# Start-up loads of x and the first V weight half: fp32 staging through SP DMAs, casts split between the Scalar and Vector engines, with the early schedule rearranged to match

A Trainium2 kernel in raw Bass for eight cores, reviewed for correctness before it was run.

## The reference

~~~python
import numpy as np
import jax
import jax.numpy as jnp
def _softmax(x, axis=-1):
    return jax.nn.softmax(x, axis=axis)
def _gelu(x):
    return jax.nn.gelu(x, approximate=True)
def _silu(x):
    return jax.nn.silu(x)
def _sigmoid(x):
    return jax.nn.sigmoid(x)
def _layernorm(x, axis=-1, eps=1e-5):
    m = jnp.mean(x, axis=axis, keepdims=True)
    v = jnp.var(x, axis=axis, keepdims=True)
    return (x - m) / jnp.sqrt(v + eps)
def _scatter_add(tgt, idx, src, axis=0):
    return tgt.at[idx].add(src)
def _segment_sum(src, seg, n):
    return jax.ops.segment_sum(src, seg, n)
kernel_name = 'mk_seq_postln_d1_jaxref_1024_54949a'
def setup_inputs(seed: int = 0):
    np.random.seed(seed)
    _w = jnp.asarray
    def _L0_attn_setup():
        import jax, jax.numpy as jnp
        import numpy as np
        DT = 1.0
        N_HEAD = 16
        key = jax.random.key(seed)
        ks = jax.random.split(key, 10)
        B, T, D = (2, 2048, 1024)
        s = 1.0 / np.sqrt(D)
        return {'x': jax.random.normal(ks[0], (B, T, D), dtype=jnp.float32), 'Wq': jax.random.uniform(ks[1], (D, D), jnp.float32, -s, s), 'bq': jnp.zeros((D,), jnp.float32), 'Wk': jax.random.uniform(ks[2], (D, D), jnp.float32, -s, s), 'bk': jnp.zeros((D,), jnp.float32), 'Wv': jax.random.uniform(ks[3], (D, D), jnp.float32, -s, s), 'bv': jnp.zeros((D,), jnp.float32), 'Wo': jax.random.uniform(ks[4], (D, D), jnp.float32, -s, s), 'bo': jnp.zeros((D,), jnp.float32), 'alpha': jnp.float32(0.01)}
    _L0_attn_in = _L0_attn_setup()
    def _L0_ffn_setup():
        import jax, jax.numpy as jnp
        import numpy as np
        BLOCK = 16
        _GRID = jnp.array([0.0, 0.5, 1.0, 1.5, 2.0, 3.0, 4.0, 6.0], dtype=jnp.float32)
        _MID = jnp.array([0.25, 0.75, 1.25, 1.75, 2.5, 3.5, 5.0], dtype=jnp.float32)
        def fp4_quant_dequant(x):
            shape = x.shape
            xb = x.reshape(shape[:-1] + (shape[-1] // BLOCK, BLOCK))
            scale = jnp.max(jnp.abs(xb), axis=-1, keepdims=True) / 6.0
            scale = jnp.maximum(scale, jnp.float32(1e-12))
            xn = xb / scale
            idx = jnp.searchsorted(_MID, jnp.abs(xn))
            q = _GRID[idx] * jnp.sign(xn) * scale
            return q.reshape(shape)
        def fp4_linear(x, w):
            xq = fp4_quant_dequant(x)
            wq = fp4_quant_dequant(w)
            return jnp.einsum('bsk,nk->bsn', xq, wq)
        key = jax.random.key(seed)
        k1, k2, k3, k4 = jax.random.split(key, 4)
        H, I = (1024, 2816)
        x = jax.random.normal(k1, (4, 4096, H), dtype=jnp.float32)
        w_gate = jax.random.normal(k2, (I, H), dtype=jnp.float32) * 0.02
        w_up = jax.random.normal(k3, (I, H), dtype=jnp.float32) * 0.02
        w_down = jax.random.normal(k4, (H, I), dtype=jnp.float32) * 0.02
        return {'x': x, 'w_gate': w_gate, 'w_up': w_up, 'w_down': w_down}
    _L0_ffn_in = _L0_ffn_setup()
    _d = {
        "L0_attn_x": _L0_attn_in["x"],
        "L0_attn_Wq": _L0_attn_in["Wq"],
        "L0_attn_bq": _L0_attn_in["bq"],
        "L0_attn_Wk": _L0_attn_in["Wk"],
        "L0_attn_bk": _L0_attn_in["bk"],
        "L0_attn_Wv": _L0_attn_in["Wv"],
        "L0_attn_bv": _L0_attn_in["bv"],
        "L0_attn_Wo": _L0_attn_in["Wo"],
        "L0_attn_bo": _L0_attn_in["bo"],
        "L0_attn_alpha": _L0_attn_in["alpha"],
        "L0_ffn_w_gate": _L0_ffn_in["w_gate"],
        "L0_ffn_w_up": _L0_ffn_in["w_up"],
        "L0_ffn_w_down": _L0_ffn_in["w_down"],
    }
    _x0 = _d["L0_attn_x"]
    _d["L0_attn_x"] = jax.random.normal(jax.random.fold_in(jax.random.key(seed), 1), (8, 2048, 1024), dtype=_x0.dtype)
    del _x0
    return _d
def reference(L0_attn_x, L0_attn_Wq, L0_attn_bq, L0_attn_Wk, L0_attn_bk, L0_attn_Wv, L0_attn_bv, L0_attn_Wo, L0_attn_bo, L0_attn_alpha, L0_ffn_w_gate, L0_ffn_w_up, L0_ffn_w_down):
    def _L0_attn_ref(x, Wq, bq, Wk, bk, Wv, bv, Wo, bo, alpha):
        import jax, jax.numpy as jnp
        import numpy as np
        DT = 1.0
        N_HEAD = 16
        B, T, D = x.shape
        H = N_HEAD
        hd = D // H
        scale = hd ** (-0.5)
        q = (x @ Wq.T + bq).reshape(B, T, H, hd)
        k = (x @ Wk.T + bk).reshape(B, T, H, hd)
        v = (x @ Wv.T + bv).reshape(B, T, H, hd)
        scores = jnp.einsum('bqhd,bkhd->bhqk', q, k) * scale
        idx = jnp.arange(T)
        lag = jnp.abs(idx[:, None] - idx[None, :]).astype(jnp.float32)
        decay = jnp.exp(-alpha * lag * DT)
        scores = scores * decay
        attn = jax.nn.softmax(scores, axis=-1)
        out = jnp.einsum('bhqk,bkhd->bqhd', attn, v).reshape(B, T, D)
        return out @ Wo.T + bo
    def _L0_ffn_ref(x, w_gate, w_up, w_down):
        import jax, jax.numpy as jnp
        import numpy as np
        BLOCK = 16
        _GRID = jnp.array([0.0, 0.5, 1.0, 1.5, 2.0, 3.0, 4.0, 6.0], dtype=jnp.float32)
        _MID = jnp.array([0.25, 0.75, 1.25, 1.75, 2.5, 3.5, 5.0], dtype=jnp.float32)
        def fp4_quant_dequant(x):
            shape = x.shape
            xb = x.reshape(shape[:-1] + (shape[-1] // BLOCK, BLOCK))
            scale = jnp.max(jnp.abs(xb), axis=-1, keepdims=True) / 6.0
            scale = jnp.maximum(scale, jnp.float32(1e-12))
            xn = xb / scale
            idx = jnp.searchsorted(_MID, jnp.abs(xn))
            q = _GRID[idx] * jnp.sign(xn) * scale
            return q.reshape(shape)
        def fp4_linear(x, w):
            xq = fp4_quant_dequant(x)
            wq = fp4_quant_dequant(w)
            return jnp.einsum('bsk,nk->bsn', xq, wq)
        gate = fp4_linear(x, w_gate)
        y = fp4_linear(x, w_up)
        h = jax.nn.silu(gate) * y
        return fp4_linear(h, w_down)
    x = L0_attn_x
    x = _layernorm(x + _L0_attn_ref(x, L0_attn_Wq, L0_attn_bq, L0_attn_Wk, L0_attn_bk, L0_attn_Wv, L0_attn_bv, L0_attn_Wo, L0_attn_bo, L0_attn_alpha), axis=-1)
    x = _layernorm(x + _L0_ffn_ref(x, L0_ffn_w_gate, L0_ffn_w_up, L0_ffn_w_down), axis=-1)
    return x
~~~

## The kernel before

This version passed the check below.

Parts that the change does not touch are left out, as marked.

~~~python
import numpy as np
import concourse.bass as bass
import concourse.mybir as mybir
from concourse.bass_utils import run_bass_kernel_spmd
from contextlib import ExitStack
F32 = mybir.dt.float32
BF16 = mybir.dt.bfloat16
U16 = mybir.dt.uint16
AF = mybir.ActivationFunctionType
ALU = mybir.AluOpType
AX = mybir.AxisListType
T = 2048
D = 1024
NP = 8
NTT = T // 128
NCT = D // 128
QC = 512
NQC = T // QC
I_FF = 2816
HF = I_FF // 2
NIT = I_FF // 128
EPS = 1e-5
S_MUL = 2.0 ** 63 / 6.0
S_MIN = 1e-12 * 2.0 ** 63
X_MUL = (1.0 - 2.0 ** -24) * 2.0 ** -63
Q_MUL = 2.0 ** 63
class Sem:
    def __init__(self, nc, es, name):
        self.h = es.enter_context(nc.semaphore(name))
# ... lines 30 to 36 left out
class Prog:
    ENGS = ("tensor", "vector", "scalar", "gpsimd", "sync")
    def __init__(self):
        self.ops = {e: [] for e in self.ENGS}
        self.own = {}
        self.seq = 0
    def op(self, eng, at, fn, waits=(), sem=None, k=1, signal=True):
        self.seq += 1
        if sem is None and signal:
# ... lines 46 to 48 left out
        for t in waits:
            assert (t.at, t.seq) < (at, self.seq), (eng, t.at, at)
        self.ops[eng].append((at, self.seq, fn, waits, sem, k, tok))
        return tok
    def finish(self):
# ... lines 54 to 59 left out
    def emit(self, eng, e):
        done = {}
        for (_, _, fn, waits, sem, k, _) in self.ops[eng]:
            need = {}
            for t in waits:
# ... lines 65 to 73 left out
def build_program():
    nc = bass.Bass("TRN2", target_bir_lowering=False)
    dram = lambda n, s, dt=F32, kind="ExternalInput": nc.dram_tensor(n, s, dt, kind=kind).ap()
# ... lines 77 to 96 left out
    wds_d = dram("wd_scr", [8, 128, I_FF], BF16, "Internal")
    den_d = dram("den_scr", [2, 2 * QC], F32, "Internal")
    rec_d = dram("rec_scr", [2, 2 * QC], F32, "Internal")
    p = Prog()
    es = ExitStack()
    with es:
        for e, n in (("tensor", "sT"), ("vector", "sV"), ("scalar", "sA"), ("gpsimd", "sG")):
            p.own[e] = Sem(nc, es, n)
        sem = lambda n: Sem(nc, es, n)
        sems = lambda n, k: [Sem(nc, es, f"{n}{i}") for i in range(k)]
        BASE = 16384
        KB = 1024
        def sb(name, cols, dt, off):
            size = cols * (4 if dt == F32 else 2)
            assert off % 32 == 0 and BASE + off + size <= 229344, (name, off, size)
            return nc.alloc_sbuf_tensor_at(name, [128, cols], dt, offset=BASE + off).ap()
        O_C = 0
        O_X = 17 * KB
        O_AT = O_X + 32 * KB
        O_R1 = O_AT + 32 * KB
        O_R2 = O_R1 + 44 * KB
        O_EV = O_R2 + 48 * KB
        O_QZ = O_EV + 10 * KB
# ... lines 120 to 125 left out
        one33 = sb("one33", 128, BF16, O_C + 640)
        bo33 = sb("bo33", D, BF16, O_C + 1 * KB)
        bvb = sb("bvb", D, F32, O_C + 5 * KB)
        tab = sb("tab", 1944, F32, O_C + 9 * KB)
        xT = sb("xTs", NCT * T, BF16, O_X).rearrange("p (q c t) -> p q c t", q=NQC, t=QC)
        attnT = sb("attnT", NP * T, BF16, O_AT).rearrange("p (c t) -> p c t", t=T)
        wqk = [[sb(f"wqk{s}{w}", NCT * 128, BF16, O_R1 + (2 * s + w) * 2 * KB)
                .rearrange("p (c m) -> p c m", m=128) for w in range(2)] for s in range(2)]
        wvs = sb("wvs", NCT * 512, BF16, O_R1 + 8 * KB).rearrange("p (c m) -> p c m", m=512)
        VW = NTT * 4 * 144
        Vt = [sb("V0", VW, BF16, O_R1 + 16 * KB), sb("V1", VW, BF16, O_R2)]
        VV = [v.rearrange("p (k n d) -> p k n d", n=4, d=144) for v in Vt]
        KT = [sb("KT0", T, BF16, O_R1 + 34 * KB), sb("KT1", T, BF16, O_R2 + 18 * KB)]
        QR = [[sb(f"Q{i}{n}", QC, BF16, o + n * KB) for n in range(4)]
              for i, o in enumerate((O_R2 + 22 * KB, O_R2 + 26 * KB, O_R1 + 38 * KB))]
        PTR = 5
        PT = [sb(f"PT{i}", 2 * QC, BF16, O_R2 + (30 + 2 * i) * KB) for i in range(PTR)]
        SD = [sb(f"SD{i}", 2 * QC, F32, O_R2 + (40 + 4 * i) * KB) for i in range(2)]
        AVs = [[sb(f"AV{h}{i}", QC, F32, O_EV + (4 * i + 2 * h) * KB) for h in range(2)]
               for i in range(2)]
        recD = sb("recD", QC, F32, O_EV + 8 * KB)
        cD = sb("cD", 8, F32, O_C + 192)
        cR = sb("cR", 8, F32, O_C + 224)
        wst = [sb(f"wst{i}", HF, F32, O_QZ + 5632 * i) for i in range(2)]
        wqo = [sb(f"wqo{i}", HF, BF16, O_QZ + 11264 + 2816 * i) for i in range(2)]
        wtr = [sb(f"wtr{i}", HF, BF16, O_QZ + 16896 + 2816 * i) for i in range(2)]
        qr = sb("qr", 88, F32, O_QZ + 22528)
        qs = sb("qs", 88, F32, O_QZ + 22880)
        ring = [sb(f"ring{i}", D, F32, O_X + 4 * KB * i) for i in range(4)]
        wo = sb("wos", NCT * D, BF16, O_X + 16 * KB).rearrange("p (c d) -> p c d", d=D)
        wdT = sb("wdT", NIT * D, BF16, O_X + 20 * KB).rearrange(
            "p (q i d) -> p q i d", i=NIT, d=128)
        wgT = sb("wgT", NIT * D, BF16, O_R1).rearrange("p (n c i) -> p n c i", c=NCT, i=128)
        wuT = sb("wuT", NIT * D, BF16, O_R1 + 44 * KB).rearrange(
            "p (n c i) -> p n c i", c=NCT, i=128)
        O_Z = O_R1 + 88 * KB
        x1qT = [sb(f"x1qT{i}", D, BF16, O_Z + 2 * KB * i).rearrange(
            "p (c t) -> p c t", t=128) for i in range(2)]
        hb = [sb(f"hb{i}", HF, F32, O_Z + 4 * KB + 5632 * i) for i in range(3)]
        hq = [sb(f"hq{i}", HF, BF16, O_Z + 20992 + 2816 * i) for i in range(2)]
        hqT = [sb(f"hqT{i}", I_FF, BF16, O_Z + 26624 + 5632 * i).rearrange(
            "p (i t) -> p i t", t=128) for i in range(2)]
        wrow = [sb(f"wrow{i}", D, F32, O_QZ + 4 * KB * i) for i in range(5)] + ring
        W_SLOT = [5, 6, 7, 8] + [(0, 1, 2, 3, 4, 5)[k % 6] for k in range(NTT - 4)]
        assert O_QZ == O_Z + 14 * KB
        stat2 = sb("stat2", 64, F32, O_C + 3 * KB)
        sg = [sb(f"sg{i}", QC, F32, O_C + 5 * KB + 2 * KB * i) for i in range(2)]
        x1q = [sb(f"x1q{i}", D, BF16, O_C + 9 * KB + 2 * KB * i) for i in range(2)]
        junk = sb("junk", D, BF16, O_C + 13 * KB)
        fr = sb("fr", 88, F32, O_C + 15 * KB)
        fs = sb("fs", 88, F32, O_C + 15 * KB + 384)
        ps = es.enter_context(nc.psum_tensor("ps", [128, 4096], F32)).ap()
# ... lines 178 to 182 left out
        TE, DV, AC, PO, SP = "tensor", "vector", "scalar", "gpsimd", "sync"
        op = p.op
        def quant_chain(src, xn, o, F, r, s):
            nb = F // 16
            blk = lambda a: a.rearrange("p (b k) -> p b k", k=16)
# ... lines 188 to 191 left out
            k = F / 1024.0
            return [
                (1.22 * k, lambda e: e.tensor_reduce(
                    out=r, in_=blk(src), axis=AX.X, op=ALU.max, apply_absolute_value=True)),
                (0.22, lambda e: e.tensor_scalar(
                    out=s, in0=r, scalar1=S_MUL, scalar2=S_MIN, op0=ALU.mult, op1=ALU.max)),
                (0.56 * k, lambda e: e.reciprocal(out=r, in_=s)),
                (1.23 * k, lambda e: e.scalar_tensor_tensor(
                    out=blk(xn), in0=blk(src), scalar=X_MUL, in1=bc(r),
                    op0=ALU.mult, op1=ALU.mult)),
                (0.69 * k, lambda e: e.tensor_scalar(
                    out=u, in0=hi, scalar1=32.0, scalar2=None, op0=ALU.add)),
                (0.43 * k, lambda e: e.tensor_scalar(
                    out=u, in0=u, scalar1=0xFFC0, scalar2=None, op0=ALU.bitwise_and)),
                (1.23 * k, lambda e: e.scalar_tensor_tensor(
                    out=blk(o), in0=blk(o), scalar=Q_MUL, in1=bc(s),
                    op0=ALU.mult, op1=ALU.mult)),
            ]
        d_x = sems("dX", 4)
        d_w = sems("dW", 2)
        d_v = sem("dWV")
        t_x, t_w, t_v = {}, {}, {}
        def load_x(c, a):
            t_x[c] = op(PO, a, lambda e: e.dma_start(
                out=xT[:, c], in_=xT_h[c].rearrange("p (c t) -> p c t", t=QC)),
                sem=d_x[c], k=16)
        def load_qk(hp, a, free):
            s = hp % 2
            for w, h in ((0, wq_h), (1, wk_h)):
                t_w[hp] = op(PO, a, lambda e, w=w, h=h: e.dma_start(
                    out=wqk[s][w], in_=h[hp].rearrange("p (c m) -> p c m", m=128)),
                    [free], sem=d_w[s], k=16)
        def load_v(g, a, free):
            t_v[g] = op(PO, a, lambda e: e.dma_start(
                out=wvs, in_=wv_h[g].rearrange("p (c m) -> p c m", m=512)),
                [free], sem=d_v, k=16)
        load_qk(0, -104, None)
        load_x(0, -103)
        load_v(0, -102, None)
        load_x(1, -101)
        load_x(2, -100)
        load_x(3, -99)
        load_qk(1, -98, None)
        d_c = sem("dC")
        for dst, src in ((bqs, bq_h), (bks, bk_h), (aneg, al_h)):
            t_c = op(SP, -100, lambda e, dst=dst, src=src: e.dma_start(out=dst, in_=src),
                     sem=d_c, k=16)
        bof = sb("bof", D, F32, O_R2 + 40 * KB)
        boh = sb("boh", D, F32, O_R2 + 44 * KB)
        d_b = sem("dB")
        t_b = op(SP, -96, lambda e: e.dma_start(out=bvb, in_=bv_h), [t_x[0]], sem=d_b, k=16)
        d_o = sem("dO")
        for r0 in (0, 32):
            t_o = op(SP, -96, lambda e, r0=r0: e.dma_start(
                out=bof[r0:r0 + 1, :], in_=bo_h), [t_x[0]], sem=d_o, k=16)
        iota = lambda c0, pat, base, cm: op(
            PO, -97, lambda e: e.iota(out=tab[:, c0[0]:c0[1]], pattern=pat, base=base,
                                      channel_multiplier=cm,
                                      allow_small_or_imprecise_dtypes=True))
        iota((0, 384), [[1, 384]], -128, -1)
        iota((384, 896), [[1, 512]], 0, 0)
        iota((896, 1408), [[-1, 512]], 511, 0)
        iota((1408, 1664), [[-1, 256]], 255, 0)
        iota((1664, 1920), [[1, 256]], 0, 0)
        iota((1920, 1932), [[128, 12]], 128, -1)
        op(PO, -97, lambda e: e.memset(nhalf, -0.5))
        t_i = iota((1932, 1944), [[128, 12]], 1, 1)
        for v in Vt:
            t_one = op(DV, -95.5, lambda e, v=v: e.memset(
                v.rearrange("p (k d) -> p k d", d=72)[:, :, 64:72], 1.0))
        op(DV, -95.5, lambda e: e.memset(one33, 1.0))
        op(DV, -95.5, lambda e: e.tensor_scalar(
            out=bq8, in0=bqs, scalar1=0.125, scalar2=None, op0=ALU.mult), [t_c])
        t1 = op(DV, -95.5, lambda e: e.tensor_scalar(
            out=aneg, in0=aneg, scalar1=-1.0, scalar2=None, op0=ALU.mult), [t_c])
        t2 = op(DV, -95.5, lambda e: e.scalar_tensor_tensor(
            out=tab, in0=tab, scalar=-1.0, in1=tab, op0=ALU.mult, op1=ALU.max), [t_i])
        t3 = op(AC, -95, lambda e: e.activation(
            out=tab, in_=tab, func=AF.Exp, scale=aneg[:, 0:1]), [t1, t2])
        t_tab = op(DV, -94, lambda e: e.tensor_scalar(
            out=tab[:, 384:1920], in0=tab[:, 384:1920], scalar1=0.125, scalar2=None,
            op0=ALU.mult), [t3])
        toep = tab[:, 0:384]
        strB = tab[:, 384:896]
        strA = tab[:, 896:1408]
        strM = tab[:, 1408:1920]
        sclB = tab[:, 1920:1932]
        sclA = tab[:, 1932:1944]
        b0 = op(DV, -94.0, lambda e: e.memset(bo33[0:64, :], 0.0))
        b1 = op(DV, -93.8, lambda e: e.tensor_copy(out=bo33[0:1, :], in_=bof[0:1, :]),
                [b0, t_o])
        b2 = op(DV, -93.7, lambda e: e.tensor_copy(out=bo33[32:33, :], in_=bof[32:33, :]),
                [b1])
        b3 = op(DV, -93.6, lambda e: e.tensor_copy(out=boh[32:33, :], in_=bo33[32:33, :]), [b2])
        t_bo = op(DV, -93.5, lambda e: e.tensor_tensor(
            out=bo33[32:33, :], in0=bof[32:33, :], in1=boh[32:33, :], op=ALU.subtract), [b3])
        units = [(hp, qc) for hp in range(NP) for qc in range(NQC)]
        NU = len(units)
        def at(u, j):
            return 16 * u + j
        steps = {}
        for u, (hp, qc) in enumerate(units):
            di = [4 * qc + i for i in range(4)]
            nd = [("N", k) for k in range(NTT) if k not in di]
            steps[u] = (nd[0:3] + [("F", di[0], di[1])] + nd[3:6] + [("D", di[0], di[1])]
                        + nd[6:9] + [("F", di[2], di[3])] + nd[9:12] + [("D", di[2], di[3])])
        BUF = [(j - (j > 7)) % 2 for j in range(16)]
        durs = []
        def dv(a, dur, fn, waits):
            durs.append((a, dur))
            return op(DV, a, fn, waits)
        first_jobs = []
        for c in range(NQC):
            if c < 2:
                first_jobs.append(("Q", 0, c))
            first_jobs.append(("K", 0, c))
            first_jobs += [("V", 0, t) for t in range(4 * c, 4 * c + 4)]
        first_jobs.append(("Q", 0, 2))
        jobs = {u: [] for u in range(NU)}
        jobs[0] = [("K", 1, 0), ("K", 1, 1)]
        jobs[1] = [("Q", 0, 3), ("K", 1, 2)]
        jobs[2] = [("Q", 1, 0), ("K", 1, 3)]
        jobs[3] = [("Q", 1, 1)]
        vj = [("V", 1, t) for t in range(NTT)]
        for u in range(NU - 2):
            if u < 16:
                jobs[u] += vj[:1]
                vj = vj[1:]
            if u < 4:
                continue
            if u // 4 + 1 < NP:
                jobs[u].append(("K", u // 4 + 1, u % 4))
            jobs[u].append(("Q", (u + 2) // 4, (u + 2) % 4))
        free_tok = [[], []]
        free_at = [-1e9, -1e9]
        bank = lambda i: ps[:, 512 * i:512 * (i + 1)]
        bfree = {i: ([], -1e9) for i in range(6)}
        PB, DB = 4, 5
        last_at = [-90.0]
        q_tok, k_tok, v_tok = {}, {}, {}
        q_last = {}
        proj_last = {}
        s_tok = {}
        slot_last = {}
        av_last = {}
        sd_exp = [None, None]
        sd_n = [0]
        sd_list, exp_put = [], set()
        def put_proj(job, keys, bi=PB):
            kind, a_, b_ = job
            ft, fa = bfree[bi]
            pt = bank(bi)
            if kind == "V":
                g, tt = a_, b_
                need = [t_x[tt // 4], t_v[g]]
            else:
                hp, c = a_, b_
                need = [t_x[c], t_w[hp]]
            tok = None
            kk = fa + 0.02
            for i in range(NCT):
                kk = max(kk, keys[i])
                if kind == "V":
                    fn = lambda e, i=i: e.matmul(
                        out=pt, lhsT=xT[:, tt // 4, i, (tt % 4) * 128:(tt % 4 + 1) * 128],
                        rhs=wvs[:, i, :], start=(i == 0), stop=(i == NCT - 1))
                else:
                    w = wqk[hp % 2][0 if kind == "Q" else 1]
                    fn = lambda e, i=i, w=w: e.matmul(
                        out=pt, lhsT=w[:, i, :], rhs=xT[:, c, i, :],
                        start=(i == 0), stop=(i == NCT - 1))
                last = i == NCT - 1
                tok = op(TE, kk, fn, ft + need if i == 0 else [], signal=last)
            ke = kk + 0.1
            if kind == "V":
                f = dv(ke, 0.69, lambda e: e.tensor_tensor(
                    out=VV[g][:, tt].rearrange("p n (h d) -> p n h d", d=72)[:, :, :, 0:64],
                    in0=pt.rearrange("p (n h d) -> p n h d", n=4, h=2),
                    in1=bvb[:, g * 512:(g + 1) * 512].rearrange("p (n h d) -> p n h d", n=4, h=2),
                    op=ALU.add), [tok, t_b])
                v_tok[(g, tt)] = f
            elif kind == "K":
                f = dv(ke, 0.75, lambda e: e.tensor_scalar(
                    out=KT[hp % 2][:, c * 512:(c + 1) * 512], in0=pt,
                    scalar1=bks[:, hp:hp + 1], scalar2=None, op0=ALU.add),
                    [tok, t_c, slot_last.get(hp - 2)])
                k_tok[(hp, c)] = f
            else:
                if bi == PB:
                    ke += 2.2
                qs_ = QR[(4 * hp + c) % 3]
                old = q_last.get(4 * hp + c - 3)
                f = op(AC, ke, lambda e: e.activation(
                    out=qs_[0], in_=pt, func=AF.Identity,
                    bias=bq8[:, hp:hp + 1], scale=0.125), [tok, t_tab, old])
                q_tok[(hp, c, 0)] = f
                for n, ok, st in ((3, True, strM), (1, c > 0, strB), (2, c < 3, strA)):
                    if ok:
                        ke += 0.05
                        f = dv(ke, 0.75, lambda e, n=n, st=st: e.scalar_tensor_tensor(
                            out=qs_[n], in0=pt, scalar=bqs[:, hp:hp + 1], in1=st,
                            op0=ALU.add, op1=ALU.mult), [f, old])
                        q_tok[(hp, c, n)] = f
            bfree[bi] = ([f], ke)
            proj_last["all"] = tok
            if kind == "Q" and c == 3 and hp + 2 < NP:
                load_qk(hp + 2, ke + 0.1, tok)
            if kind == "V" and g == 0 and tt == NTT - 1:
                load_v(1, ke + 0.1, tok)
        def score(u, kt, half, n, q0, q1, out, a, need, signal):
            hp, r0 = units[u][0], 64 * half
            return op(TE, a, lambda e: e.matmul(
                out=out, lhsT=KT[hp % 2][r0:r0 + 64, kt * 128:(kt + 1) * 128],
                rhs=QR[u % 3][n][r0:r0 + 64, q0:q1], start=True, stop=True,
                tile_position=(r0, 0)), need, signal=signal)
        def put_score(u, j, nominal):
            hp, qc = units[u]
            st = steps[u][j]
            buf = BUF[j]
            pt = sc_ps[buf]
            if st[0] == "N":
                n = 1 if st[1] < 4 * qc else 2
            else:
                n = 3
            need = free_tok[buf] + [q_tok[(hp, qc, n)]] + [k_tok[(hp, k // 4)] for k in st[1:]]
            need_d = []
            b = j // 4
# ... lines 419 to 436 left out
            else:
                q0 = 256 if j == 3 else 0
                for i, k in enumerate(st[1:]):
                    for half in range(2):
                        c0 = 512 * half + 256 * i
# ... lines 442 to 445 left out
            if j % 4 == 1:
# ... lines 447 to 450 left out
                f = dv(km, 0.69, lambda e: e.tensor_tensor(
# ... lines 452 to 454 left out
                    in1=toep[:, x0:x0 + 256].unsqueeze(1).broadcast_to([128, 2, 256]),
                    op=ALU.mult), [tok, t_tab, old, t_bo if u == 0 else None])
                bfree[DB] = ([f], km)
                s_tok[(u, 8 * n + 7)] = (f, km)
# ... lines 459 to 467 left out
        def put_exp(u, j):
            hp, qc = units[u]
            st = steps[u][j]
            exp_put.add((u, j))
            tok, a0 = s_tok[(u, j)]
            k0 = max(ex_last[0] + 0.02, at(u, j) + 1.0, a0 + 0.05)
            ri = pt_n[0] % PTR
# ... lines 475 to 477 left out
            ex_last[0] = k0
            need = [tok, pt_free[ri], t_tab]
            if st[0] == "D":
                f = op(AC, k0, lambda e: e.activation(
                    out=PT[ri], in_=SD[j // 8], func=AF.Exp), need)
                sd_exp[j // 8] = f
            else:
                src = sc_ps[BUF[j]]
                if st[0] == "N":
                    m = 4 * qc - st[1] - 1 if st[1] < 4 * qc else st[1] - 4 * qc - 4
                    scl = (sclB if st[1] < 4 * qc else sclA)[:, m:m + 1]
                    f = op(AC, k0, lambda e: e.activation(
                        out=PT[ri], in_=src, func=AF.Exp, scale=scl), need)
                else:
                    for i in range(2):
                        m = 1 - i if j == 3 else i
                        scl = (sclB if j == 3 else sclA)[:, m:m + 1]
                        part = lambda t, i=i: t.rearrange("p (h q) -> p h q", h=2)[
                            :, :, 256 * i:256 * i + 256]
                        f = op(AC, k0, lambda e, scl=scl, part=part: e.activation(
                            out=part(PT[ri]), in_=part(src), func=AF.Exp, scale=scl),
                            need if i == 0 else [], signal=i == 1)
                free_tok[BUF[j]], free_at[BUF[j]] = [f], k0
            g = hp // 4
            first, last = j == 0, j == 15
            need = [f] + [v_tok[(g, k)] for k in st[1:]] + [t_one if u == 0 and first else None]
            ka = max([k0 + (1.5 if first else 0.5), av_at[0] + 0.02]
                     + [t.at + 0.02 for t in need if t is not None])
            if first and u > 0:
                need = need + evac[u - 1]
                ka = max([ka] + [t.at + 0.02 for t in evac[u - 1]])
            if st[0] == "N":
                prods = [(h, st[1], 512 * h, 0, 512) for h in range(2)]
            else:
                q0 = 256 if j in (3, 15) else 0
                prods = [(h, k, 512 * h + 256 * i if st[0] == "F" else 256 * h + 512 * i, q0, 256)
                         for i, k in enumerate(st[1:]) for h in range(2)]
            for i, (h, k, c0, q0, w) in enumerate(prods):
                tok = op(TE, ka, lambda e, h=h, k=k, c0=c0, q0=q0, w=w: e.matmul(
                    out=ps_ab[h][:, q0:q0 + w], lhsT=VV[g][:, k, hp % 4, 8 * h:8 * h + 128],
                    rhs=PT[ri][:, c0:c0 + w], start=first, stop=j > 12,
                    skip_group_check=True), need if i == 0 else [], signal=i == len(prods) - 1)
            av_at[0] = ka
            pt_free[ri] = tok
            av_last[hp] = tok
            if last:
                put_norm(u, ka, tok)
        d_n1 = sem("dN1")
        d_n2 = sem("dN2")
        d_n3 = sem("dN3")
        d_n4 = sem("dN4")
        recip = [None]
        def put_norm(u, ka, av):
            hp, qc = units[u]
            s = u % 2
            ev = []
            for half in range(2):
                ev.append(dv(ka + 0.1 + 0.01 * half, 0.68, lambda e, half=half: e.tensor_copy(
                    out=AVs[s][half], in_=ps_ab[half]), [av, norm.get(u - 2)]))
            evac[u] = ev
            for half, row in enumerate((64, 56)):
                t1 = op(PO, ka + 0.5, lambda e, half=half, row=row: e.dma_start(
                    out=den_d[s:s + 1, half * QC:(half + 1) * QC],
                    in_=AVs[s][half][row:row + 1, :]), ev, sem=d_n1, k=16)
            t2 = op(PO, ka + 0.6, lambda e: e.dma_start(
                out=cD, in_=den_d[s].rearrange("(p j) -> p j", j=8)), [t1, recip[0]],
                sem=d_n2, k=16)
            t3 = dv(ka + 5.5, 0.15, lambda e: e.reciprocal(out=cR, in_=cD), [t2, rec_st[0]])
            recip[0] = t3
            t4 = op(PO, ka + 5.6, lambda e: e.dma_start(
                out=rec_d[s].rearrange("(p j) -> p j", j=8), in_=cR), [t3], sem=d_n3, k=16)
            rec_st[0] = t4
            for half in range(2):
                t5 = op(PO, ka + 5.7, lambda e, half=half: e.dma_start(
                    out=recD[64 * half:64 * half + 64, :],
                    in_=rec_d[s:s + 1, half * QC:(half + 1) * QC].broadcast_to([64, QC])),
                    [t4, norm.get(u - 1)], sem=d_n4, k=16)
            km = ka + 14.0 if u < NU - 1 else ka + 14.0 + 9.0
            for half in range(2):
                lo = slice(64 * half, 64 * half + 64)
                norm[u] = dv(km + 0.1 * half, 0.68, lambda e, half=half, lo=lo: e.tensor_tensor(
                    out=attnT[lo, hp, qc * QC:(qc + 1) * QC], in0=AVs[s][half][lo, :],
                    in1=recD[lo, :], op=ALU.mult), [t5])
        rec_st = [None]
        for i, job in enumerate(first_jobs):
            put_proj(job, [-48.0 + 2.0 * i] * 8, bi=(4, 5, 0, 1, 2, 3)[i % 6])
        for i in range(2):
            free_tok[i] = bfree[2 * i][0] + bfree[2 * i + 1][0]
            free_at[i] = max(bfree[2 * i][1], bfree[2 * i + 1][1])
        exps = [(u, j) for u in range(NU) for j in range(16)]
        xi = 0
        def drain(cond):
            nonlocal xi
            while cond():
                put_exp(*exps[xi])
                xi += 1
        seq = []
        for u in range(NU):
            for j in range(16):
                if steps[u][j][0] != "D":
                    seq.append((at(u, j) - 0.98, "S", u, j))
            n = len(jobs[u])
            for i, job in enumerate(jobs[u]):
                b_ = at(u, 4 * (i * 4 // n) + 0.6)
                seq.append((b_, "P", job, [b_ + x for x in (0, 0, 0, 1, 1, 1, 2, 2)]))
        seq.sort(key=lambda t: t[0])
        for nominal, kind, a_, b_ in seq:
            if kind == "P":
                put_proj(a_, b_)
            else:
                drain(lambda: free_at[BUF[b_]] > 1e8
                      or a_ > 0 and b_ % 4 == 0 and (a_ - 1, 8 * (b_ // 8) + 7) not in exp_put)
                put_score(a_, b_, nominal)
        drain(lambda: xi < len(exps))
        A_END = ex_last[0] + 4.0
# ... lines 593 to 597 left out
        for n in range(NIT):
            chunks.append((wg_r[n], wgs_d[n], D))
            chunks.append((wu_r[n], wus_d[n], D))
        for n in range(8):
            for h in range(2):
                chunks.append((wd_r[n, :, h * HF:(h + 1) * HF],
                               wds_d[n, :, h * HF:(h + 1) * HF], HF))
        d_wl = sems("dWL", 2)
        d_wt = sems("dWT", 2)
        d_ws = sems("dWS", 2)
        U_US, P_US = 1.27, 0.95
        t_of = lambda a: a * U_US if a > 0 else a * P_US
        k_of = lambda t: t / U_US if t > 0 else t / P_US
        durs.sort()
        def fill_gaps(slack):
            t, i, out, ka = t_of(-18.0), 0, [], -18.0
            while i < len(durs) and durs[i][0] <= ka:
                i += 1
            for _, _, F in chunks:
                for d, _ in quant_chain(wst[0][:, 0:F], wst[0][:, 0:F], wqo[0][:, 0:F], F, qr, qs):
                    while i < len(durs) and t + d > t_of(durs[i][0]) + slack:
                        t = max(t, t_of(durs[i][0])) + durs[i][1]
                        ka = durs[i][0]
                        i += 1
                    nk = durs[i][0] if i < len(durs) else 1e9
                    ka = max(ka + 1e-5, min(k_of(t), nk - 0.005))
                    out.append((ka, k_of(t)))
                    t += d
            return out, k_of(t)
        for slack in (0.2, 0.4, 0.6, 0.8, 1.0, 1.5, 2.0, 3.0, 5.0, 8.0):
            places, q_end = fill_gaps(slack)
            if q_end < at(NU - 1, 2):
                break
        places = iter(places)
        nxt = next(places)
        w_read, w_tr, w_st = {}, {}, {}
        loads = {}
        def w_load(k, a):
            src, _, F = chunks[k]
            loads[k] = op(SP, a, lambda e: e.dma_start(out=wst[k % 2][:, 0:F], in_=src),
                          [w_read.get(k - 2), t_x[3] if k < 2 else None],
                          sem=d_wl[k % 2], k=16)
        w_load(0, -40.0)
        w_load(1, -39.9)
        prev = None
        for k, (src, dst, F) in enumerate(chunks):
            s = k % 2
            x = wst[s][:, 0:F]
            o = wqo[s][:, 0:F]
            for n, (dur, fn) in enumerate(quant_chain(x, x, o, F, qr, qs)):
                need = [prev]
                if n == 0:
                    need.append(loads[k])
                if n == 4:
                    need.append(w_tr.get(k - 2))
                prev = op(DV, nxt[0], fn, need)
                nxt = next(places, (nxt[0] + 1e-5, q_end))
                cur = nxt[0]
                if n == 4:
                    w_read[k] = prev
                    if k + 2 < len(chunks):
                        w_load(k + 2, cur)
            t3 = wtr[s][:, 0:F].rearrange("p (c i) -> p c i", i=128)
            w_tr[k] = op(SP, cur + 0.1, lambda e, t3=t3, o=o: e.dma_start_transpose(
                out=t3, in_=o), [prev, w_st.get(k - 2)], sem=d_wt[s], k=16)
            w_st[k] = op(SP, cur + 5.0, lambda e, dst=dst, s=s, F=F: e.dma_start(
                out=dst, in_=wtr[s][:, 0:F]), [w_tr[k]], sem=d_ws[s], k=16)
        W_DONE = cur + 5.0
        t_ws = [w_st[len(chunks) - 2], w_st[len(chunks) - 1]]
# ... lines 667 to 669 left out
        SLOT = 0.222
        gate = t_attn + [prev] + t_ws + [av_last[NP - 1]]
        pe_gate = list(free_tok[0]) + list(free_tok[1])
        started = set()
        def fop(eng, a, fn, waits=(), sem=None, k=1, signal=True):
            waits = list(waits)
            if eng not in started:
                started.add(eng)
                waits += gate if eng == SP else pe_gate
            return op(eng, a, fn, waits, sem=sem, k=k, signal=signal)
        d_wo = sem("dWO")
        t_pj = proj_last["all"]
        t_wo = op(PO, at(30, 9), lambda e: e.dma_start(
            out=wo, in_=wo_h.rearrange("p (c d) -> p c d", d=D)), [t_pj], sem=d_wo, k=16)
        SEG = [(0, 4), (4, 4), (8, 3), (11, 4), (15, 4), (19, 3)]
        d_wg = sems("dWG", 6)
        d_wu = sems("dWU", 6)
        t_wg, t_wu = {}, {}
        wgs_r = wgs_d.rearrange("n p x -> p n x")
        wus_r = wus_d.rearrange("n p x -> p n x")
        flat = lambda a: a.rearrange("p n c i -> p n (c i)")
        for c, (n0, nn) in enumerate(SEG):
            a, was = ((at(30, 1), [t_pj]), (at(24, 5), [v_tok[(1, NTT - 1)]]),
                      (at(25, 5), [av_last[3]]), (at(26, 5), [av_last[3]]),
                      (at(28, 9), [av_last[3], slot_last[6]]),
                      (at(30, 5), [slot_last[6], q_last[29]]))[c]
            t_wg[c] = op(SP, a, lambda e, n0=n0, nn=nn: e.dma_start(
                out=flat(wgT[:, n0:n0 + nn]), in_=wgs_r[:, n0:n0 + nn, :]),
                was + t_wgu, sem=d_wg[c], k=16)
        d_rl = sems("dRL", 4)
        d_rs = sems("dRS", 4)
        d_wl2 = sems("dYL", 9)
        d_ws2 = sems("dYS", 9)
        d_xt = sems("dXT", 2)
        d_ht = [sems("dHTa", 2), sems("dHTb", 2)]
        d_wdl = sems("dWDL", 2)
        x_r = x_h.rearrange("(t p) d -> t p d", p=128)
# ... lines 707 to 729 left out
        def fill(until):
            while queue:
# ... lines 732 to 735 left out
                c.step()
        def urgent(t, dur, fn, waits):
            fill(t)
            a = max([t, dve[0]] + [w.at + 0.001 for w in waits if w is not None])
            tk = fop(DV, a, fn, waits)
            dve[0] = a + dur
            return tk, a + dur
# ... lines 743 to 855 left out
        def start_x1(tt, t):
# ... lines 857 to 863 left out
            if tt >= 2:
                force(x1_chain[tt - 2], 7)
            def done_(tok, t_):
                b_ = max([t_ + 0.05] + ([xt_last[tt - 2].at + 0.01] if tt >= 2 else []))
                x1q_tr[tt] = fop(SP, b_, lambda e: e.dma_start_transpose(
# ... lines 869 to 886 left out
        def segment(tt, ci, xt):
# ... lines 888 to 891 left out
            F = nn * 128
# ... lines 893 to 927 left out
            if ci % 3 == 2:
                idx = 2 * tt + half
                q = idx % 2
                def done_(tok, t_):
                    fr_ = d_last.get(tt - 2)
                    b_ = max(t_ + 0.05, fr_.at + 0.01 if fr_ else 0.0)
# ... lines 934 to 1004 left out
        LAG = 1
# ... lines 1006 to 1012 left out
        END = pe[0] + 100.0
        for r in sorted(out_last):
            op(SP, END, lambda e, r=r: e.wait_ge(d_rs[r].h, d_rs[r].n), [], signal=False)
        p.finish()
        with nc.Block() as block:
# ... lines 1018 to 1033 left out
def kernel(L0_attn_x, L0_attn_Wq, L0_attn_bq, L0_attn_Wk, L0_attn_bk,
# ... lines 1035 to 1038 left out
    B = x.shape[0]
# ... lines 1040 to 1042 left out
    ins = {
# ... lines 1044 to 1050 left out
        "bv_b": f32(np.tile(np.asarray(L0_attn_bv).reshape(1, D), (128, 1))),
        "bo_b": f32(np.asarray(L0_attn_bo).reshape(1, D)),
        "alpha_b": f32(np.tile(np.asarray(L0_attn_alpha).reshape(1, 1), (128, 1))),
# ... lines 1054 to 1063 left out
~~~

## The change

The casting GpSimd DMAs for the four x chunks and the first half of Wv are replaced by plain fp32 loads from the SP queue into staging buffers. The Scalar engine casts the first half of each buffer to bf16 and the Vector engine casts the second half, so projection matmuls can start on half a chunk. The staging buffers borrow space that is idle at start-up: the attnT region, V1, the PT and SD rings, and the weight-quantisation area. `bof` and `boh`, the V1 ones, the bias split, the projection order and the start of weight quantisation move to fit.

~~~diff
--- before.py
+++ after.py
@@ -150,8 +150,12 @@
         wqo = [sb(f"wqo{i}", HF, BF16, O_QZ + 11264 + 2816 * i) for i in range(2)]
         wtr = [sb(f"wtr{i}", HF, BF16, O_QZ + 16896 + 2816 * i) for i in range(2)]
         qr = sb("qr", 88, F32, O_QZ + 22528)
         qs = sb("qs", 88, F32, O_QZ + 22880)
+        xst = [sb(f"xst{i}", NCT * QC, F32, o) for i, o in enumerate(
+            (O_AT, O_AT + 16 * KB, O_R2, O_R2 + 30 * KB))]
+        vst = sb("vst", NCT * 512, F32, O_QZ)
+        FIRST_AT = -48.0
         ring = [sb(f"ring{i}", D, F32, O_X + 4 * KB * i) for i in range(4)]
         wo = sb("wos", NCT * D, BF16, O_X + 16 * KB).rearrange("p (c d) -> p c d", d=D)
         wdT = sb("wdT", NIT * D, BF16, O_X + 20 * KB).rearrange(
             "p (q i d) -> p q i d", i=NIT, d=128)
@@ -206,45 +210,65 @@
                 (1.23 * k, lambda e: e.scalar_tensor_tensor(
                     out=blk(o), in0=blk(o), scalar=Q_MUL, in1=bc(s),
                     op0=ALU.mult, op1=ALU.mult)),
             ]
-        d_x = sems("dX", 4)
+        d_x = [sems(f"dX{i}", 4) for i in range(2)]
         d_w = sems("dW", 2)
         d_v = sem("dWV")
+        d_v0 = sems("dWVh", 2)
         t_x, t_w, t_v = {}, {}, {}
-        def load_x(c, a):
-            t_x[c] = op(PO, a, lambda e: e.dma_start(
-                out=xT[:, c], in_=xT_h[c].rearrange("p (c t) -> p c t", t=QC)),
-                sem=d_x[c], k=16)
+        HW = NCT * QC // 2
+        AC_DV = (AC, DV)
+        def cast_load(a, ac, src, dst, stage, sm):
+            toks = []
+            for h in range(2):
+                lo = slice(HW * h, HW * h + HW)
+                ld = op(SP, a + 0.1 * h, lambda e, lo=lo: e.dma_start(
+                    out=stage[:, lo], in_=src[:, lo]), sem=sm[h], k=16)
+                for i in range(2):
+                    c = slice(HW * h + HW // 2 * i, HW * h + HW // 2 * (i + 1))
+                    if h == 0:
+                        tk = op(AC, ac + 0.01 * i, lambda e, c=c: e.activation(
+                            out=dst[:, c], in_=stage[:, c], func=AF.Identity), [ld])
+                    else:
+                        tk = op(DV, ac + 0.01 * i, lambda e, c=c: e.tensor_copy(
+                            out=dst[:, c], in_=stage[:, c]), [ld])
+                toks.append(tk)
+            return toks
+        def load_x(c, a, ac):
+            t_x[c] = cast_load(a, ac, xT_h[c], xT[:, c].rearrange("p c t -> p (c t)"),
+                               xst[c], [d_x[h][c] for h in range(2)])
         def load_qk(hp, a, free):
             s = hp % 2
             for w, h in ((0, wq_h), (1, wk_h)):
                 t_w[hp] = op(PO, a, lambda e, w=w, h=h: e.dma_start(
                     out=wqk[s][w], in_=h[hp].rearrange("p (c m) -> p c m", m=128)),
                     [free], sem=d_w[s], k=16)
         def load_v(g, a, free):
-            t_v[g] = op(PO, a, lambda e: e.dma_start(
+            t = op(PO, a, lambda e: e.dma_start(
                 out=wvs, in_=wv_h[g].rearrange("p (c m) -> p c m", m=512)),
                 [free], sem=d_v, k=16)
+            t_v[g] = [t, t]
         load_qk(0, -104, None)
-        load_x(0, -103)
-        load_v(0, -102, None)
-        load_x(1, -101)
-        load_x(2, -100)
-        load_x(3, -99)
         load_qk(1, -98, None)
         d_c = sem("dC")
         for dst, src in ((bqs, bq_h), (bks, bk_h), (aneg, al_h)):
-            t_c = op(SP, -100, lambda e, dst=dst, src=src: e.dma_start(out=dst, in_=src),
+            t_c = op(SP, -110, lambda e, dst=dst, src=src: e.dma_start(out=dst, in_=src),
                      sem=d_c, k=16)
-        bof = sb("bof", D, F32, O_R2 + 40 * KB)
-        boh = sb("boh", D, F32, O_R2 + 44 * KB)
+        load_x(0, -104, -60.0)
+        t_v[0] = cast_load(-103, -59.0, wv_h[0], wvs.rearrange("p c m -> p (c m)"),
+                           vst, d_v0)
+        bof = sb("bof", D, F32, O_EV)
+        boh = sb("boh", D, F32, O_EV + 4 * KB)
         d_b = sem("dB")
-        t_b = op(SP, -96, lambda e: e.dma_start(out=bvb, in_=bv_h), [t_x[0]], sem=d_b, k=16)
+        t_b = op(SP, -102, lambda e: e.dma_start(out=bvb, in_=bv_h), sem=d_b, k=16)
+        load_x(1, -101, FIRST_AT + 2.0 * 6 - 5.0)
+        load_x(2, -100, FIRST_AT + 2.0 * 12 - 5.0)
+        load_x(3, -99, FIRST_AT + 2.0 * 18 - 5.0)
         d_o = sem("dO")
         for r0 in (0, 32):
-            t_o = op(SP, -96, lambda e, r0=r0: e.dma_start(
-                out=bof[r0:r0 + 1, :], in_=bo_h), [t_x[0]], sem=d_o, k=16)
+            t_o = op(SP, -98, lambda e, r0=r0: e.dma_start(
+                out=bof[r0:r0 + 1, :], in_=bo_h), sem=d_o, k=16)
         iota = lambda c0, pat, base, cm: op(
             PO, -97, lambda e: e.iota(out=tab[:, c0[0]:c0[1]], pattern=pat, base=base,
                                       channel_multiplier=cm,
                                       allow_small_or_imprecise_dtypes=True))
@@ -255,11 +279,13 @@
         iota((1664, 1920), [[1, 256]], 0, 0)
         iota((1920, 1932), [[128, 12]], 128, -1)
         op(PO, -97, lambda e: e.memset(nhalf, -0.5))
         t_i = iota((1932, 1944), [[128, 12]], 1, 1)
-        for v in Vt:
-            t_one = op(DV, -95.5, lambda e, v=v: e.memset(
-                v.rearrange("p (k d) -> p k d", d=72)[:, :, 64:72], 1.0))
+        t_one = {}
+        for g, v in enumerate(Vt):
+            t_one[g] = op(DV, (-95.5, -10.0)[g], lambda e, v=v: e.memset(
+                v.rearrange("p (k d) -> p k d", d=72)[:, :, 64:72], 1.0),
+                ([], t_x[2])[g])
         op(DV, -95.5, lambda e: e.memset(one33, 1.0))
         op(DV, -95.5, lambda e: e.tensor_scalar(
             out=bq8, in0=bqs, scalar1=0.125, scalar2=None, op0=ALU.mult), [t_c])
         t1 = op(DV, -95.5, lambda e: e.tensor_scalar(
@@ -276,15 +302,15 @@
         strA = tab[:, 896:1408]
         strM = tab[:, 1408:1920]
         sclB = tab[:, 1920:1932]
         sclA = tab[:, 1932:1944]
-        b0 = op(DV, -94.0, lambda e: e.memset(bo33[0:64, :], 0.0))
-        b1 = op(DV, -93.8, lambda e: e.tensor_copy(out=bo33[0:1, :], in_=bof[0:1, :]),
+        b0 = op(DV, -9.6, lambda e: e.memset(bo33[0:64, :], 0.0))
+        b1 = op(DV, -9.5, lambda e: e.tensor_copy(out=bo33[0:1, :], in_=bof[0:1, :]),
                 [b0, t_o])
-        b2 = op(DV, -93.7, lambda e: e.tensor_copy(out=bo33[32:33, :], in_=bof[32:33, :]),
+        b2 = op(DV, -9.4, lambda e: e.tensor_copy(out=bo33[32:33, :], in_=bof[32:33, :]),
                 [b1])
-        b3 = op(DV, -93.6, lambda e: e.tensor_copy(out=boh[32:33, :], in_=bo33[32:33, :]), [b2])
-        t_bo = op(DV, -93.5, lambda e: e.tensor_tensor(
+        b3 = op(DV, -9.3, lambda e: e.tensor_copy(out=boh[32:33, :], in_=bo33[32:33, :]), [b2])
+        t_bo = op(DV, -9.2, lambda e: e.tensor_tensor(
             out=bo33[32:33, :], in0=bof[32:33, :], in1=boh[32:33, :], op=ALU.subtract), [b3])
         units = [(hp, qc) for hp in range(NP) for qc in range(NQC)]
         NU = len(units)
         def at(u, j):
@@ -301,13 +327,12 @@
             durs.append((a, dur))
             return op(DV, a, fn, waits)
         first_jobs = []
         for c in range(NQC):
-            if c < 2:
+            if c < 3:
                 first_jobs.append(("Q", 0, c))
             first_jobs.append(("K", 0, c))
             first_jobs += [("V", 0, t) for t in range(4 * c, 4 * c + 4)]
-        first_jobs.append(("Q", 0, 2))
         jobs = {u: [] for u in range(NU)}
         jobs[0] = [("K", 1, 0), ("K", 1, 1)]
         jobs[1] = [("Q", 0, 3), ("K", 1, 2)]
         jobs[2] = [("Q", 1, 0), ("K", 1, 3)]
@@ -342,12 +367,12 @@
             ft, fa = bfree[bi]
             pt = bank(bi)
             if kind == "V":
                 g, tt = a_, b_
-                need = [t_x[tt // 4], t_v[g]]
+                need = list(zip(t_x[tt // 4], t_v[g]))
             else:
                 hp, c = a_, b_
-                need = [t_x[c], t_w[hp]]
+                need = [(t, t_w[hp]) for t in t_x[c]]
             tok = None
             kk = fa + 0.02
             for i in range(NCT):
                 kk = max(kk, keys[i])
@@ -360,9 +385,10 @@
                     fn = lambda e, i=i, w=w: e.matmul(
                         out=pt, lhsT=w[:, i, :], rhs=xT[:, c, i, :],
                         start=(i == 0), stop=(i == NCT - 1))
                 last = i == NCT - 1
-                tok = op(TE, kk, fn, ft + need if i == 0 else [], signal=last)
+                tok = op(TE, kk, fn, (ft if i == 0 else []) + (list(need[i // 4]) if i % 4 == 0 else []),
+                         signal=last)
             ke = kk + 0.1
             if kind == "V":
                 f = dv(ke, 0.69, lambda e: e.tensor_tensor(
                     out=VV[g][:, tt].rearrange("p n (h d) -> p n h d", d=72)[:, :, :, 0:64],
@@ -499,9 +525,9 @@
                             need if i == 0 else [], signal=i == 1)
                 free_tok[BUF[j]], free_at[BUF[j]] = [f], k0
             g = hp // 4
             first, last = j == 0, j == 15
-            need = [f] + [v_tok[(g, k)] for k in st[1:]] + [t_one if u == 0 and first else None]
+            need = [f] + [v_tok[(g, k)] for k in st[1:]] + [t_one[g] if first else None]
             ka = max([k0 + (1.5 if first else 0.5), av_at[0] + 0.02]
                      + [t.at + 0.02 for t in need if t is not None])
             if first and u > 0:
                 need = need + evac[u - 1]
@@ -559,9 +585,9 @@
                     out=attnT[lo, hp, qc * QC:(qc + 1) * QC], in0=AVs[s][half][lo, :],
                     in1=recD[lo, :], op=ALU.mult), [t5])
         rec_st = [None]
         for i, job in enumerate(first_jobs):
-            put_proj(job, [-48.0 + 2.0 * i] * 8, bi=(4, 5, 0, 1, 2, 3)[i % 6])
+            put_proj(job, [FIRST_AT + 2.0 * i] * 8, bi=(4, 5, 0, 1, 2, 3)[i % 6])
         for i in range(2):
             free_tok[i] = bfree[2 * i][0] + bfree[2 * i + 1][0]
             free_at[i] = max(bfree[2 * i][1], bfree[2 * i + 1][1])
         exps = [(u, j) for u in range(NU) for j in range(16)]
@@ -609,9 +635,9 @@
         t_of = lambda a: a * U_US if a > 0 else a * P_US
         k_of = lambda t: t / U_US if t > 0 else t / P_US
         durs.sort()
         def fill_gaps(slack):
-            t, i, out, ka = t_of(-18.0), 0, [], -18.0
+            t, i, out, ka = t_of(-9.0), 0, [], -9.0
             while i < len(durs) and durs[i][0] <= ka:
                 i += 1
             for _, _, F in chunks:
                 for d, _ in quant_chain(wst[0][:, 0:F], wst[0][:, 0:F], wqo[0][:, 0:F], F, qr, qs):
@@ -634,12 +660,12 @@
         loads = {}
         def w_load(k, a):
             src, _, F = chunks[k]
             loads[k] = op(SP, a, lambda e: e.dma_start(out=wst[k % 2][:, 0:F], in_=src),
-                          [w_read.get(k - 2), t_x[3] if k < 2 else None],
+                          [w_read.get(k - 2)] + (t_v[0] if k < 2 else []),
                           sem=d_wl[k % 2], k=16)
-        w_load(0, -40.0)
-        w_load(1, -39.9)
+        w_load(0, -20.0)
+        w_load(1, -19.9)
         prev = None
         for k, (src, dst, F) in enumerate(chunks):
             s = k % 2
             x = wst[s][:, 0:F]
~~~

## The check

The check is the build for the chip, then a run in the instruction-level simulator with its race detector on. The run must end, and the outputs must be finite and agree with the reference within bounds. The ways it can end:

A. it passes
B. a data race: two accesses to the same memory (SBUF, PSUM or DRAM) that nothing orders, a PSUM bank conflict among them
C. a semaphore race: a wait that different increments can meet, or an increment or clear that is not ordered with a wait and can change what the wait sees
D. deadlock or hang: instructions wait on each other for ever, whether the build finds the cycle, the simulator stops, or the run times out
E. NaN or inf turns up in an output or on the way
F. wrong values: finite, but they differ from the reference by more than the check allows
G. a read of memory that was never written or still holds another tile's data, or an access out of bounds
H. the build refuses the kernel: no space, an operand or instruction that the hardware rules do not allow, or a check of the builder such as low-precision accumulation
I. the chip stops the program with an error

## The review, before the run

**Staging buffers against later owners.** This is the main risk, since `xst` and `vst` alias live buffers. In KB from BASE:
- `xst[0]` and `xst[1]` cover 49–81, which is attnT.
- `xst[2]` covers 125–141, the first 16 of V1's 18 KB.
- `xst[3]` covers 155–171, which is PT0–PT4, SD0 and half of SD1.
- `vst` covers 183–199, which is wst0, wst1, wqo0 and most of wqo1. It ends at byte 16384; `wtr` begins at 16896.
- KT1 (143–147) and QR0/QR1 (147–155) are untouched.

attnT: its first write is `norm[0]`, after every AV product of unit 0. Those need K tiles from all four x chunks, so all casts are finished.

V1: the ones memset now carries `([], t_x[2])[g]`, which holds the Scalar and Vector tokens of the last pieces. Earlier pieces are covered by in-order counts. The V(1,t) evacuations follow PE matmuls queued after K(0,2), which waited for both halves.

PT and SD: `put_exp` has no explicit wait on `t_x[3]`. K(0,3) is first job 18, at -48+36 = -12. Its matmul 0 waits for the Scalar half and matmul 4 for the Vector half. The first score is near -0.98 on the same in-order PE queue, and each exp or SD write waits for a score. Closed.

vst: `(t_v[0] if k < 2 else [])` puts both cast tokens on the first two weight loads. wqo writes follow `loads[0]` through the `prev` chain.

**bof/boh moved onto AVs.** The last reader is `t_bo` at -9.2. The SD product of unit 0 still waits `t_bo if u == 0`. Evacuation of unit 0 follows AV, which follows the exp of that SD, so the write to AVs is ordered. Both `bo_h` DMAs share dO, and b1 waits for the final token, 32.

**Half-chunk waits.** HW = 2048 columns, which is four of the eight contraction tiles. `need[i // 4]` at i = 0 and 4 matches tiles 0–3 and 4–7, for xT and wvs alike. `zip(t_x, t_v)` pairs the same halves. The four 1024-column pieces cover all 4096 columns, so nothing is left unwritten. `t_v[1] = [t, t]` keeps the later load valid. Its overwrite of wvs waits for the last V(0,15) matmul.

**Semaphores.** Each x half has its own semaphore (`d_x[h][c]`), as does each V half. Each gets one DMA and one wait value of 16. dWV now serves only g=1.

**Deadlock.** Every wait must precede its user in `(at, seq)`, and queues are sorted by that order, so no cycle can form. Casts for chunks 1–3 sit at -41, -29 and -17, before their jobs at -36, -24 and -12. SP has no wait before `w_load` at -20.

**Projection order.** Q(0,2) moves to job 12 on bank 4, with its reads ending near -21.6. Bank 4 is next used at -12 and waits on `bfree`. The last first job is V(0,15) at -4 on bank 2, carried into `free_tok[1]`.

**Build rules.** The SP loads are fp32 to fp32, assuming the unseen `xT_h` and `wv_h` keep the `dram` default. The Trainium skill's DMA page ties casting to GpSimd; here the cast is on compute engines. Identity with default bias matches the existing Exp call. Space and 32-byte alignment hold.

**Least trusted: `fill_gaps`.** Starting at -9 instead of -18 removes Vector time. The chunks need about 44×5.58 + 16×7.59 = 367 µs. Free time to `at(31,2)` is roughly 380 µs by the listed durations. A slack near 1–2 µs wastes almost nothing, so a place should be found. The gate/up chunks end near unit 21, before their first reload at `at(24,5)`. Two chunks still span more than the 4.9 schedule units that `w_st[k-2]` before `w_tr[k]` demands.

**Numerics.** The values are the same bf16 casts, and accumulation order is unchanged.

Chances: A 86%, B 5%, C 1%, D 1%, E 1%, F 2%, G 1%, H 3%, I 0%.

Forecast: A

## The result

The version passed the check. It also gave the right result on a Trainium2 chip.

## Why

The change passes because each staging buffer is emptied before the bytes it borrows get their next owner, and each half chunk has its own completion signal. The counterfactual slips below were not run.

**vst against the weight loads.** `vst` fills O_QZ bytes 0–16383. wst0 is bytes 0–5631, wst1 is 5632–11263, and the two wqo buffers run from 11264 to 16895.
- The Scalar engine reads the first 8 KB of `vst` and the Vector engine reads the second.
- The first two weight loads carry `(t_v[0] if k < 2 else [])`, a list of both cast tokens.
- With only the Vector token, the load into wst0 would have no stated order against the Scalar cast that still reads those bytes.
- wqo is written later on the Vector queue, behind `loads[0]`.

**xst[2] against V1.** `xst[2]` takes the first 16 of V1's 18 KB.
- The memset of ones moved from -95.5 to -10.0 and waits on `([], t_x[2])[g]`.
- Left at -95.5 with no wait, it would be unordered against the SP load that fills `xst[2]`, and the load could erase the ones.
- The V(1,t) evacuations come later on the same Vector queue. They also wait for PE work that follows the chunk-2 matmuls.

**xst[3] against PT and SD.** `xst[3]` spans 155–171 KB, which is PT0–PT4, SD0 and half of SD1. `put_exp` names no `t_x[3]` token, so the order is indirect.
- K(0,3) is first job 18, at -48 + 36 = -12. Its matmuls 0 and 4 wait for the two cast halves.
- The first score follows on the same PE queue at about -0.98, and the exps wait on score tokens.
- A score queued ahead of K(0,3) would lose this order.

**bof and boh.** The old offset, O_R2 + 40 KB = 165 KB, now lies inside `xst[3]`, so they move to O_EV, which is AVs.
- `t_bo` is the last reader of both. It sits at -9.2 on the Vector queue, which also writes AVs.
- The unit-0 SD product waits on `t_bo if u == 0`.
- Left at 165 KB, the `bo_h` DMA and the `xst[3]` load would both write the same bytes.

**Half-chunk waits.** `HW = NCT * QC // 2` is 2048 columns, four of the eight contraction tiles. The wait is `list(need[i // 4]) if i % 4 == 0`, so matmul 0 takes the Scalar half and matmul 4 the Vector half.
- `zip(t_x[tt // 4], t_v[g])` pairs like halves of x and Wv.
- Each returned token is that of the second piece. The first piece is earlier on the same engine and is covered.
- Waiting only on `need[0]` would let matmuls 4–7 read columns whose cast may not have run.

**Semaphores.** Every half has its own semaphore (`d_x[h][c]`, `d_v0[h]`) with one DMA of 16. The Trainium skill's DMA page warns that two in-flight DMAs on one semaphore can satisfy an intermediate wait too early. One semaphore with waits of 16 and 32 would have had that weakness.

**No cycle.** `op` asserts `(t.at, t.seq) < (at, self.seq)` for every wait, so the order of time and sequence is a topological order of the whole program, provided each queue is sorted by it; the sorting is in lines left out.

**Not settled.** Part of the semaphore emission is left out, so which waits reach the instruction stream is not visible. No run shows the slack that `fill_gaps` chose or the time saved. The pass shows the values are within bounds, not that the engine casts match the old DMA cast bit for bit.

## On a chip

This version also gave the right result on a Trainium2 chip, so that question is closed for the runs made. In general a simulator pass leaves open how DMA completions interleave on silicon: the Trainium skill's DMA page says the engines of one transfer finish independently and only the full count of 16 means the data landed. The code's one semaphore per half, each with a single wait value of 16, respects that rule.

## The review in hindsight

The forecast of A was right. The deciding step was mapping each staging buffer to kilobytes and asking who next writes those bytes. The hardest case was `xst[3]`, which has no explicit token: "K(0,3) is first job 18, at -48+36 = -12", followed by the score on the same PE queue.

One statement went further than the code shows. "The values are the same bf16 casts" assumes that the DMA cast and the engine casts round alike; the check proves only agreement within bounds. The doubt about `fill_gaps` rested on rough totals of Vector time. The data order there is held by tokens (`loads[k]`, `prev`, `w_tr`, `w_st`) and not by the places chosen, but the places still had to satisfy the assert in `op`: `w_tr[k]` must be placed after `w_st[k - 2]`, which sits 5.0 units past its chunk. A bad placement would have stopped the build, so the doubt was a fair one.

For V1 the review took the longer route through PE. The shorter one is that the memset waiting on `t_x[2]` sits ahead of the V1 evacuations on the Vector queue.

## What to carry to other kernels

When a change borrows idle memory for staging, write out the byte range of each borrowed buffer, list every later owner, and find the token, or the queue order behind a wait on that token, between the last staging read and the owner's first write. Do not count queue order between a DMA's write and a later DMA on the same bytes, or between a write and a later read of it on the same engine: put a semaphore wait between them. Include small tenants such as memsets and bias rows that used to live there. When two engines each empty half of a buffer, the next owner must be ordered after both. When one transfer becomes two halves waited for separately, give each its own semaphore and check that the matmul index where each wait sits matches the column split.
